# Modulated causal attention, then six local-attention and gated feed-forward layers

A Trainium2 kernel in raw Bass, and a series of changes to it. Each change is traced through the code, then its result is given.

The kernel records instructions into one `Queue` per engine, and `play` later emits them with the `wait_ge` items that the tokens asked for. After the modulation vectors and the folded query-key product are built, `together` interleaves two contexts, each with its own SBUF work places and a `Ring` of four PSUM banks, over the eight batch entries. `causal` runs full causal attention and stores its result to `x1d`; then each of the six layers runs `local` windowed attention and the `feed` block on `xb`. PE does the matmuls and transposes, AC the exponentials and most PSUM copies, DV reductions and elementwise work, GP part of the rotary products, and SP the DMAs. Ordering between engines is by counted semaphores: a producer returns a token, and a place's `free` list holds the tokens that its next writer must wait for.

## The inputs

The reference program's inputs, by name, type and shape:

~~~text
L0_attn_x: float32 [8, 512, 128]
L0_attn_Wq: float32 [128, 1024]
L0_attn_Wk: float32 [128, 1024]
L0_attn_Wv: float32 [128, 1024]
L0_attn_Wo: float32 [1024, 128]
L0_attn_bo: float32 [128]
L0_ffn_Wqkv: float32 [6, 128, 3072]
L0_ffn_q_scale: float32 [6, 64]
L0_ffn_k_scale: float32 [6, 64]
L0_ffn_Wo: float32 [6, 1024, 128]
L0_ffn_ln_g: float32 [6, 128]
L0_ffn_ln_b: float32 [6, 128]
L0_ffn_W1: float32 [6, 128, 682]
L0_ffn_b1: float32 [6, 682]
L0_ffn_W2: float32 [6, 341, 128]
L0_ffn_b2: float32 [6, 128]
L0_c: float32 [8, 128]
L0_wmod: float32 [128, 768]
~~~

## The kernel

This version passes the check below.

~~~python
from contextlib import ExitStack
import numpy as np
import concourse.bass as bass
from concourse import mybir
F32 = mybir.dt.float32
BF16 = mybir.dt.bfloat16
ALU = mybir.AluOpType
ACT = mybir.ActivationFunctionType
AXX = mybir.AxisListType.X
NB = 8
S = 512
D = 128
NH = 16
DH = 64
L = 6
W = 32
NT = S // 128
FF = 341
FP = [128, 128, FF - 256]
NEG = -1e30
LN2 = 0.6931471805599453
V_BO, V_LAYER, V_B1 = 0, 1, 5
V_COLS = 1 + L * 10
class Queue:
    def __init__(self, name, sem):
        self.name, self.sem, self.count, self.items, self.waited = name, sem, 0, [], {}
    def wait(self, *tokens):
        need = {}
        for t in tokens:
            if t is not None and t[1] > need.get(t[0], (None, 0))[1]:
                need[t[0]] = t
        for key, t in need.items():
            if self.waited.get(key, 0) < t[1]:
                self.waited[key] = t[1]
                self.items.append(("wait", t[2], t[1]))
    def do(self, fn, *tokens, signal=True):
        self.wait(*tokens)
        if signal:
            self.count += 1
            self.items.append(("do", fn, self.sem, 1))
            return (self.name, self.count, self.sem)
        self.items.append(("do", fn, None, 0))
        return None
    def dma(self, slot, out, in_, *tokens):
        self.wait(*tokens)
        slot.count += 16
        self.items.append(("do", lambda e: e.dma_start(out, in_), slot.sem, 16))
        return (slot.name, slot.count, slot.sem)
    def play(self, eng):
        for it in self.items:
            if it[0] == "wait":
                eng.wait_ge(it[1], it[2])
            else:
                ins = it[1](eng)
                if it[2] is not None:
                    ins.then_inc(it[2], it[3])
class Slot:
    def __init__(self, name, sem):
        self.name, self.sem, self.count = name, sem, 0
class Place:
    def __init__(self, ap):
        self.ap, self.free = ap, []
class Ring:
    def __init__(self, places):
        self.places, self.at = places, 0
    def take(self):
        p = self.places[self.at % len(self.places)]
        self.at += 1
        return p
def constants():
    f = np.float32
    pos = np.arange(S)
    half = np.arange(0, DH, 2, dtype=f)
    inv = (f(1.0) / np.power(f(10000.0), half / f(DH))).astype(f)
    freqs = (pos.astype(f)[:, None] * inv[None, :]).astype(f).astype(np.float64)
    base = ((half + f(0.4 * DH)) / f(1.4 * DH)).astype(f).astype(np.float64)
    scale = base[None, :] ** ((pos - S // 2) / (W // 2))[:, None]
    cos, sin = np.cos(freqs), np.sin(freqs)
    rows = []
    for s in (8.0 * scale, 1.0 / scale):
        rows.append((np.concatenate([cos * s, cos * s], -1), np.concatenate([-sin * s, sin * s], -1)))
    tab = np.zeros((2, 128, NT, 2, DH), f)
    for qk in range(2):
        for cs in range(2):
            tab[cs, :, :, qk, :] = rows[qk][cs].reshape(NT, 128, DH).transpose(1, 0, 2)
    import ml_dtypes
    bf = ml_dtypes.bfloat16
    p = np.arange(128)[:, None]
    r = np.arange(64)[None, :]
    pw = p % W
    ok = np.where(r < W, pw <= r, (r - W) <= pw)
    first = ok & ~((p < W) & (r < W))
    mp = np.where(ok, 0.0, NEG)
    mp0 = np.where(first, 0.0, NEG)
    maskp = np.stack([np.concatenate([np.tile(mp0, (1, 4)), np.tile(mp, (1, 4))], 1), np.tile(mp, (1, 8))], 1)
    j = np.arange(128)[:, None]
    i = np.arange(160)[None, :]
    maskt = np.tile(np.where((j <= i) & (i <= j + W), 0.0, NEG), (1, 2))
    q = np.arange(128)[:, None]
    k = np.arange(128)[None, :]
    maskaq = np.where(k <= q, 0.0, NEG)
    maskak = np.where(k >= q, 0.0, NEG)
    masks = np.concatenate([maskp.reshape(128, 1024), maskt, maskaq, maskak, np.eye(128)], 1).astype(bf)
    sel = np.repeat(np.eye(8), 128, 1).astype(bf)
    mats = np.concatenate([np.eye(128), np.eye(128) - 1.0 / 128, np.full((128, 128), 1.0 / 128)], 1).astype(f)
    return {"tab": tab.reshape(2, 128, NT * 2 * DH), "masks": masks, "sel": sel, "mats": mats}
def program(nc, xt, wqt, wkt, wv, wo, wqkv, wof, w1, w2, vecs, scl, ct, wmod, tab, masks, sel, mats, out):
    ctx = ExitStack()
    with ctx:
        def sb(name, shape, dt=F32):
            return ctx.enter_context(nc.sbuf_tensor(name, shape, dt))
        def sem(name):
            return ctx.enter_context(nc.semaphore(name))
        PE = Queue("pe", sem("s_pe"))
        AC = Queue("act", sem("s_act"))
        DV = Queue("dve", sem("s_dve"))
        GP = Queue("pool", sem("s_pool"))
        SP = Queue("sync", None)
        def slot(name):
            return Slot(name, sem("s_" + name))
        t_mats = sb("t_mats", [128, 384])
        ident, center, mean = t_mats[:, 0:128], t_mats[:, 128:256], t_mats[:, 256:384]
        t_masks = sb("t_masks", [128, 1024 + 320 + 384], BF16)
        maskp = [t_masks[:, 512 * n:512 * n + 512] for n in range(2)]
        maskt = t_masks[:, 1024:1344]
        maskaq, maskak, identb = (t_masks[:, 1344 + 128 * n:1472 + 128 * n] for n in range(3))
        t_sel = sb("t_sel", [8, 8 * 128], BF16)
        t_tab = [sb(f"t_tab{n}", [128, NT, 2, DH]) for n in range(2)]
        t_rot = [sb(f"t_rot{n}", [128, NT, 2, DH]) for n in range(2)]
        t_scl = sb("t_scl", [128, 2, DH])
        t_vec = sb("t_vec", [128, V_COLS])
        t_mod = sb("t_mod", [128, 6, NB])
        t_ct = sb("t_ct", [128, 3, NB])
        xb = sb("xb", [128, NB, S + 1])
        xn = sb("xn", [128, NB, S])
        wbig = sb("wbig", [128, 3 * 1024])
        wout = sb("wout", [128, 8, 128])
        w1r = sb("w1r", [128, 2 * FF])
        w2r = sb("w2r", [128, 3, 128])
        b1s = sb("b1s", [128, 6])
        class Ctx:
            pass
        C = []
        for n in range(2):
            c = Ctx()
            c.qt = [Place(sb(f"qt{n}{x}", [128, 4, W + S])) for x in "qk"]
            c.qh = [Place(sb(f"qh{n}{x}", [128, 4, W + S], BF16)) for x in "qk"]
            c.v = Place(sb(f"v{n}", [128, NT, 8, 65]))
            c.pt = Ring([Place(sb(f"pt{n}{i}", [128, 8 * 160])) for i in range(2)])
            c.wk = Ring([Place(sb(f"wk{n}{i}", [128, 512])) for i in range(6)])
            c.ot = Place(sb(f"ot{n}", [128, 4, S]))
            c.acc = Place(sb(f"acc{n}", [128, S]))
            c.ngm = Place(sb(f"ngm{n}", [8, S + W], BF16))
            c.sm = Ring([Place(sb(f"sm{n}{i}", [128, 32])) for i in range(12)])
            c.ps = Ring([Place(ctx.enter_context(nc.psum_tensor(f"ps{n}{i}", [128, 512], F32))) for i in range(4)])
            C.append(c)
        def mm(o, l, r, *tokens, start=True, stop=True, signal=False, **kw):
            return PE.do(lambda e: e.matmul(o, l, r, start=start, stop=stop, skip_group_check=True, **kw),
                         *tokens, signal=signal)
        def tr(o, i, idn, *tokens, signal=False):
            return PE.do(lambda e: e.transpose(o, i, idn), *tokens, signal=signal)
        def act(o, i, f, *tokens, **kw):
            return AC.do(lambda e: e.activation(o, i, f, **kw), *tokens)
        def tt(q, o, a, b, op, *tokens):
            return q.do(lambda e: e.tensor_tensor(o, a, b, op), *tokens)
        def ts(q, o, a, s1, s2, o0, o1, *tokens):
            if o1 is None:
                return q.do(lambda e: e.tensor_scalar(o, a, s1, None, o0), *tokens)
            return q.do(lambda e: e.tensor_scalar(o, a, s1, s2, o0, o1), *tokens)
        def copy(q, o, i, *tokens):
            return q.do(lambda e: e.tensor_copy(o, i), *tokens)
        def reduce(o, i, op, *tokens):
            return DV.do(lambda e: e.tensor_reduce(o, i, AXX, op), *tokens)
        def recip(o, i, *tokens):
            return DV.do(lambda e: e.reciprocal(o, i), *tokens)
        def fill(o, value, *tokens):
            return DV.do(lambda e: e.memset(o, value), *tokens)
        def stt(o, a, s, b, o0, o1, *tokens):
            return DV.do(lambda e: e.scalar_tensor_tensor(out=o, in0=a, scalar=s, in1=b, op0=o0, op1=o1), *tokens)
        s_c = slot("const")
        for o, i in ((t_mats[:, :], mats), (t_masks[:, :], masks), (t_sel[:, :], sel),
                     (t_tab[0][:, :, :, :].rearrange("p a b c -> p (a b c)"), tab[0]),
                     (t_tab[1][:, :, :, :].rearrange("p a b c -> p (a b c)"), tab[1]),
                     (t_vec[:, :], vecs), (t_ct[:, 0, :], ct)):
            const_in = SP.dma(s_c, o, i)
        s_x = slot("x")
        for b in range(NB):
            x_in = SP.dma(s_x, xb[:, b, 0:S], xt[b])
        s_wa = slot("wa")
        wqk_in = SP.dma(s_wa, wbig[:, 0:1024].rearrange("p (a c) -> p a c", a=8), wqt.rearrange("(a p) c -> p a c", p=128))
        wqk_in = SP.dma(s_wa, wbig[:, 1024:2048].rearrange("p (a c) -> p a c", a=8), wkt.rearrange("(a p) c -> p a c", p=128))
        wqk_in = wv_in = SP.dma(s_wa, wbig[:, 2048:3072], wv)
        s_wo = slot("wo")
        wo_in = SP.dma(s_wo, wout[:, :, :], wo.rearrange("(a p) c -> p a c", p=128))
        s_wm = slot("wm")
        wmod_t = xn[:, 0, :]
        wm_in = SP.dma(s_wm, xn[:, 0:2, 0:384], wmod.rearrange("p (a c) -> p a c", a=2))
        pads = []
        t_eps = sb("t_eps", [128, 2])
        pads.append(fill(t_eps[:, 0:1], 1e-5))
        pads.append(fill(t_eps[:, 1:2], 10.0 * LN2))
        for c in C:
            for k in range(2):
                for t in (c.qt[k].ap, c.qh[k].ap):
                    pads.append(fill(t[:, :, S:S + W] if k == 0 else t[:, :, 0:W], 0.0))
            pads.append(fill(c.ngm.ap[:, S:S + W], 0.0))
            pads.append(fill(c.v.ap[:, :, :, 64:65], 1.0))
        ready = pads[-1]
        ex = act(t_ct[:, 1, :], t_ct[:, 0, :], ACT.Exp, const_in, ready, scale=-1.0)
        a1 = ts(DV, t_ct[:, 1, :], t_ct[:, 1, :], 1.0, None, ALU.add, None, ex)
        a1 = recip(t_ct[:, 2, :], t_ct[:, 1, :], a1)
        silu = tt(DV, t_ct[:, 1, :], t_ct[:, 0, :], t_ct[:, 2, :], ALU.mult, a1)
        bank = C[0].ps.take()
        for j in range(6):
            pm = mm(bank.ap[:, 8 * j:8 * j + 8], xn[:, j // 3, 128 * (j % 3):128 * (j % 3) + 128], t_ct[:, 1, :],
                    silu, wm_in, start=(j == 0), stop=(j == 5), signal=True)
        mod = copy(DV, t_mod[:, :, :].rearrange("p a b -> p (a b)"), bank.ap[:, 0:48], pm)
        bank.free = [mod]
        for j in (1, 4):
            mod = ts(DV, t_mod[:, j, :], t_mod[:, j, :], 1.0, None, ALU.add, None, mod)
        for j in (2, 5):
            g = t_mod[:, j, :]
            m1 = ts(DV, t_ct[:, 0, :], g, 0.0, None, ALU.is_ge, None, mod)
            m1 = ts(DV, t_ct[:, 0, :], t_ct[:, 0, :], 2.0, -1.0, ALU.mult, ALU.add, m1)
            m2 = ts(DV, t_ct[:, 2, :], g, -1.0, None, ALU.mult, None, m1)
            m2 = tt(DV, t_ct[:, 2, :], t_ct[:, 2, :], g, ALU.max, m2)
            m2 = ts(DV, t_ct[:, 2, :], t_ct[:, 2, :], 0.25, None, ALU.max, None, m2)
            mod = tt(DV, g, t_ct[:, 0, :], t_ct[:, 2, :], ALU.mult, m2)
        mods = mod
        pm_wm = pm
        afold = xn[:, 4:8, :].rearrange("p a b -> p (a b)")
        fold = []
        for g in range(4):
            bank_e, bank_o = C[g % 2].ps.take(), C[g % 2].ps.take()
            for r in range(4):
                h = 4 * g + r
                bk = (bank_e, bank_o)[h % 2]
                rows = slice(64 * (h % 2), 64 * (h % 2) + 64)
                pm = mm(bk.ap[:, 128 * (r // 2):128 * (r // 2) + 128],
                        wbig[rows, 128 * (h // 2):128 * (h // 2) + 128],
                        wbig[rows, 1024 + 128 * (h // 2):1152 + 128 * (h // 2)], wqk_in, *bk.free,
                        signal=True)
            dst = afold[:, 512 * g:512 * g + 512].rearrange("p (a e c) -> p a e c", a=2, e=2)
            for e_, bk in enumerate((bank_e, bank_o)):
                f = act(dst[:, :, e_, :], bk.ap[:, 0:256].rearrange("p (a c) -> p a c", a=2), ACT.Copy, pm, scale=0.125)
                bk.free = [f]
            fold.append(f)
        fold = fold[-1]
        x_ready = {b: x_in for b in range(NB)}
        x_read = {b: [] for b in range(NB)}
        def rsqrt(c, src, dst, tmp, shift, *tokens):
            sc, bi = (2.0 ** 20, t_eps[:, 1:2]) if shift else (1.0, 0.0)
            a = act(tmp, src, ACT.Ln, *tokens, scale=sc)
            a = act(dst, tmp, ACT.Exp, a, scale=-0.5, bias=bi)
            d = tt(DV, tmp, dst, dst, ALU.mult, a)
            d = tt(DV, tmp, tmp, src, ALU.mult, d)
            d = ts(DV, tmp, tmp, -0.5, 1.5, ALU.mult, ALU.add, d)
            return tt(DV, dst, dst, tmp, ALU.mult, d)
        def layernorm(c, src, dst, t_src, *dst_free):
            pc, pv = c.ps.take(), c.ps.take()
            ctr = mm(pc.ap[:, :], center, src, t_src, *pc.free, signal=True)
            wq, wr, wt = c.wk.take(), c.wk.take(), c.wk.take()
            sq = act(wq.ap[:, :], pc.ap[:, :], ACT.Square, ctr, *wq.free)
            var = mm(pv.ap[:, :], mean, wq.ap[:, :], sq, *pv.free, signal=True)
            v = ts(DV, wr.ap[:, :], pv.ap[:, :], 1e-5, None, ALU.add, None, var, *wr.free)
            pv.free = [v]
            r = rsqrt(c, wr.ap[:, :], wq.ap[:, :], wt.ap[:, :], False, v, *wt.free)
            done = tt(DV, dst, pc.ap[:, :], wq.ap[:, :], ALU.mult, r, *dst_free)
            pc.free, wq.free, wr.free, wt.free = [done, sq], [done], [done], [done]
            return done, ctr
        def finish_heads(c, half, o_place, t, o_done):
            bank = c.ps.take()
            for i in range(4):
                p = tr(bank.ap[:, 128 * i:128 * i + 128], o_place.ap[:, 128 * i:128 * i + 128], ident,
                       o_done, *bank.free, signal=(i == 3))
            o_place.free = [p]
            e = act(c.ot.ap[:, :, 128 * t:128 * t + 128], bank.ap[:, :].rearrange("p (a b) -> p a b", a=4), ACT.Copy,
                    p, *c.ot.free)
            bank.free = [e]
            return e
        def project_out(c, b, half, ot_done, w_in, emit):
            bank = c.ps.take()
            for i in range(4):
                p = mm(bank.ap[:, :], wout[:, 4 * half + i, :], c.ot.ap[:, i, :], ot_done, w_in, *bank.free,
                       start=(i == 0), stop=(i == 3), signal=(i == 3))
            c.ot.free = [p]
            if half == 0:
                a = act(c.acc.ap[:, :], bank.ap[:, :], ACT.Copy, p, *c.acc.free)
                bank.free = [a]
                c.acc_done = a
                return p
            s = tt(DV, c.acc.ap[:, :], bank.ap[:, :], c.acc.ap[:, :], ALU.add, p, c.acc_done)
            bank.free = [s]
            c.acc.free = [emit(s)]
            return p
        def v_chunk(c, src, t, wcols, t_src, w_in):
            bank = c.ps.take()
            p = mm(bank.ap[:, :], src[:, 128 * t:128 * t + 128], wbig[:, wcols:wcols + 512], t_src, w_in, *bank.free,
                   signal=True)
            v = act(c.v.ap[:, t, :, 0:64], bank.ap[:, :].rearrange("p (h d) -> p h d", h=8), ACT.Copy,
                    p, ready, *c.v.free)
            bank.free = [v]
            return p, v
        def causal(c, b):
            ht, hh = c.qt[1].ap[:, 0, 0:S], c.qh[1].ap[:, 0, 0:S]
            done, read = layernorm(c, xb[:, b, 0:S], ht, x_ready[b], *c.qt[1].free, *c.qh[1].free)
            hdone = ts(DV, ht, ht, t_mod[:, 1, b:b + 1], t_mod[:, 0, b:b + 1], ALU.mult, ALU.add, done, mods)
            hcast = copy(DV, hh, ht, hdone)
            yield
            last = None
            for half in range(2):
                for t in range(NT):
                    p, v_done = v_chunk(c, ht, t, 2048 + 512 * half, hdone, wv_in)
                c.v.free = []
                yield
                o_half = c.obig
                for g in range(2):
                    yt, yh = c.qt[0].ap, c.qh[0].ap
                    for r in range(4):
                        h = 8 * half + 4 * g + r
                        bank = c.ps.take()
                        p = mm(bank.ap[:, :], afold[:, 128 * h:128 * h + 128], ht, hdone, fold, *bank.free, signal=True)
                        y1 = act(yt[:, r, 0:S], bank.ap[:, :], ACT.Copy, p, *c.qt[0].free)
                        y2 = copy(DV, yh[:, r, 0:S], yt[:, r, 0:S], y1, *c.qh[0].free)
                        bank.free = [y1]
                    c.qt[0].free, c.qh[0].free = [], []
                    yield
                    m = c.sm.take()
                    for i in range(NT):
                        for r in range(4):
                            bank = c.ps.take()
                            n = 128 * (i + 1)
                            mm(bank.ap[:, 0:n], yh[:, r, 128 * i:128 * i + 128], hh[:, 0:n], y2, hcast, *bank.free,
                               start=True, stop=False)
                            p = mm(bank.ap[:, n - 128:n], identb, maskaq, start=False, stop=True, signal=True)
                            mx = reduce(m.ap[:, 4 * i + r:4 * i + r + 1], bank.ap[:, 0:n], ALU.max, p, *m.free)
                            bank.free = [mx]
                        yield
                    c.qh[0].free = [p]
                    bank = c.ps.take()
                    for i in range(NT):
                        p = tr(bank.ap[0:4, 128 * i:128 * i + 128], m.ap[:, 4 * i:4 * i + 4], ident, mx, *bank.free,
                               signal=(i == NT - 1))
                    m.free = [p]
                    ng = act(c.ngm.ap[0:4, 0:S], bank.ap[0:4, :], ACT.Copy, p, *c.ngm.free, scale=-1.0)
                    bank.free = [ng]
                    yield
                    for r in range(4):
                        h8 = 4 * g + r
                        pt = c.pt.take()
                        off = 0
                        offs = []
                        for j in range(NT):
                            n = S - 128 * j
                            bank = c.ps.take()
                            mm(bank.ap[:, 0:n], ht[:, 128 * j:128 * j + 128], yt[:, r, 128 * j:S], y1, hdone,
                               *bank.free, start=True, stop=False)
                            mm(bank.ap[:, 0:n], t_sel[0:4, 128 * r:128 * r + 128], c.ngm.ap[0:4, 128 * j:S], ng,
                               start=False, stop=False)
                            p = mm(bank.ap[:, 0:128], identb, maskak, start=False, stop=True, signal=True)
                            ex = act(pt.ap[:, off:off + n], bank.ap[:, 0:n], ACT.Exp, p, *pt.free)
                            bank.free = [ex]
                            offs.append(off)
                            off += n
                        yield
                        bank = c.ps.take()
                        first = True
                        for i in range(NT):
                            for j in range(i + 1):
                                at = offs[j] + 128 * (i - j)
                                p = mm(bank.ap[:, 65 * i:65 * i + 65], pt.ap[:, at:at + 128], c.v.ap[:, j, h8, :],
                                       ex, v_done, *bank.free, start=first, stop=(i == NT - 1 and j == i),
                                       signal=(i == NT - 1 and j == i))
                                first = False
                        pt.free = [p]
                        rc = c.sm.take()
                        pv = bank.ap[:, 0:260].rearrange("p (a b) -> p a b", a=4)
                        d = recip(rc.ap[:, 0:4], pv[:, :, 64], p, *rc.free)
                        o = tt(DV, o_half.ap[:, :, 64 * r:64 * r + 64], pv[:, :, 0:64],
                               rc.ap[:, 0:4].unsqueeze(2).to_broadcast([128, 4, 64]), ALU.mult, d, *o_half.free, mods, pm_wm)
                        rc.free = [o]
                        bank.free = [o]
                        yield
                    c.qt[0].free = [p]
                    c.ngm.free = [p]
                    c.v.free = [p]
                    for tp in range(2):
                        bank = c.ps.take()
                        for y in range(4):
                            t, i = 2 * tp + y // 2, y % 2
                            p = tr(bank.ap[:, 128 * y:128 * y + 128], o_half.ap[:, t, 128 * i:128 * i + 128], ident, o,
                                   *bank.free, signal=(y == 3))
                        e = act(c.ot.ap[:, 2 * g:2 * g + 2, 256 * tp:256 * tp + 256].rearrange(
                            "p a (t n) -> p t a n", t=2), bank.ap[:, :].rearrange("p (t a n) -> p t a n", t=2, a=2),
                            ACT.Copy, p, *c.ot.free)
                        bank.free = [e]
                    o_half.free = [p]
                c.ot.free = []
                yield
                def emit(s):
                    z = ts(DV, c.acc.ap[:, :], c.acc.ap[:, :], t_vec[:, V_BO:V_BO + 1], t_mod[:, 2, b:b + 1],
                           ALU.add, ALU.mult, s)
                    z = tt(DV, xb[:, b, 0:S], xb[:, b, 0:S], c.acc.ap[:, :], ALU.add, z, read)
                    c.x1 = z
                    return z
                last = project_out(c, b, half, e, wo_in, emit)
                yield
            c.qt[1].free, c.qh[1].free = [last], [last]
            x1 = c.x1
            wp = c.wk.take()
            keep = SP.dma(s_x1[b], x1d[b], xb[:, b, 0:S], x1)
            done, read = layernorm(c, xb[:, b, 0:S], wp.ap[:, :], x1, *wp.free)
            z = fill(xb[64:128, b, 0:1], 0.0, read, keep)
            a = ts(DV, xb[0:64, b, 0:S], wp.ap[0:64, :], t_mod[0:64, 4, b:b + 1], t_mod[0:64, 3, b:b + 1],
                   ALU.mult, ALU.add, done, keep)
            a2 = ts(DV, xb[64:128, b, 1:S + 1], wp.ap[64:128, :], t_mod[64:128, 4, b:b + 1],
                    t_mod[64:128, 3, b:b + 1], ALU.mult, ALU.add, done, z)
            wp.free = [a2]
            x_ready[b] = a2
            kept[b] = keep
            yield
        def local(c, b, li):
            src = xb[:, b, :]
            xt_ = x_ready[b]
            for half in range(2):
                for k in range(2):
                    col = 1024 * k + 512 * half
                    for t in range(NT):
                        bank = c.ps.take()
                        p = mm(bank.ap[:, :], src[:, 128 * t:128 * t + 128], wbig[:, col:col + 512], xt_, c.w_in,
                               *bank.free, signal=True)
                        wn, wu, ww = c.wk.take(), c.wk.take(), c.wk.take()
                        s1, s2, s3 = c.sm.take(), c.sm.take(), c.sm.take()
                        sq = act(ww.ap[:, :], bank.ap[:, :], ACT.Square, p, *ww.free)
                        ss = reduce(s1.ap[:, 0:8], ww.ap[:, :].rearrange("p (h d) -> p h d", h=8), ALU.add, sq, *s1.free)
                        ss = ts(DV, s1.ap[:, 0:8], s1.ap[:, 0:8], 1e-24, None, ALU.max, None, ss)
                        rn = rsqrt(c, s1.ap[:, 0:8], s2.ap[:, 0:8], s3.ap[:, 0:8], True, ss, *s2.free, *s3.free)
                        q3 = lambda a: a.rearrange("p (h d) -> p h d", h=8)
                        n = tt(DV, q3(wn.ap[:, :]), q3(bank.ap[:, :]),
                               s2.ap[:, 0:8].unsqueeze(2).to_broadcast([128, 8, 64]), ALU.mult, rn, *wn.free)
                        bank.free = [n, sq]
                        for s_ in (s1, s2, s3):
                            s_.free = [n]
                        u = tt(DV, q3(wu.ap[:, :]), q3(wn.ap[:, :]),
                               t_rot[0][:, t, k, :].unsqueeze(1).to_broadcast([128, 8, 64]), ALU.mult,
                               n, c.rot, *wu.free)
                        q4 = lambda a: a.rearrange("p (h e d) -> p h e d", h=8, e=2)
                        v = n
                        for e_ in range(2):
                            v = tt(GP, q4(ww.ap[:, :])[:, :, e_, :], q4(wn.ap[:, :])[:, :, 1 - e_, :],
                                   t_rot[1][:, t, k, 32 * e_:32 * e_ + 32].unsqueeze(1).to_broadcast([128, 8, 32]),
                                   ALU.mult, v, ss, c.rot, n)
                        w_ = tt(GP, wu.ap[:, :], wu.ap[:, :], ww.ap[:, :], ALU.add, v, u)
                        wn.free, ww.free = [u, v], [w_]
                        yield
                        bank = c.ps.take()
                        for i in range(4):
                            p = tr(bank.ap[:, 128 * i:128 * i + 128], wu.ap[:, 128 * i:128 * i + 128], ident, w_,
                                   *bank.free, signal=(i == 3))
                        wu.free = [p]
                        o = W if k else 0
                        b3 = bank.ap[:, :].rearrange("p (a b) -> p a b", a=4)
                        e1 = act(c.qt[k].ap[:, :, o + 128 * t:o + 128 * t + 128], b3, ACT.Copy, p, ready, *c.qt[k].free)
                        e2 = copy(DV, c.qh[k].ap[:, :, o + 128 * t:o + 128 * t + 128],
                                  c.qt[k].ap[:, :, o + 128 * t:o + 128 * t + 128], e1, ready, *c.qh[k].free)
                        bank.free = [e1]
                    c.qt[k].free, c.qh[k].free = [], []
                qk32, qk16 = e1, e2
                for t in range(NT):
                    p, v_done = v_chunk(c, src, t, 2048 + 512 * half, xt_, c.w_in)
                c.v.free = []
                x_read[b] = [p]
                yield
                m = c.sm.take()
                for tp in range(2):
                    be, bo = c.ps.take(), c.ps.take()
                    for bk in (be, bo):
                        mm(bk.ap[:, :], identb, maskp[tp], *bk.free, start=True, stop=False)
                    for tq in range(2):
                        t = 2 * tp + tq
                        for i in range(4):
                            for e_, bk in enumerate((be, bo)):
                                rows = slice(64 * e_, 64 * e_ + 64)
                                for g in range(4):
                                    o = 256 * tq + 64 * i
                                    last = tq == 1 and i == 3 and g == 3
                                    p = mm(bk.ap[32 * g:32 * g + 32, o:o + 64],
                                           c.qh[0].ap[rows, i, 128 * t + 32 * g:128 * t + 32 * g + 32],
                                           c.qh[1].ap[rows, i, 128 * t + 32 * g:128 * t + 32 * g + 64], qk16,
                                           start=False, stop=last, signal=last,
                                           tile_position=(64 * e_, 32 * g))
                    for e_, bk in enumerate((be, bo)):
                        mx = reduce(m.ap[:, 16 * tp:16 * tp + 16].rearrange("p (t e i) -> p t e i", t=2, e=2)[:, :, e_, :],
                                    bk.ap[:, :].rearrange("p (t i r) -> p t i r", t=2, i=4), ALU.max, p, *m.free)
                        bk.free = [mx]
                    yield
                c.qh[0].free, c.qh[1].free = [p], [p]
                bank = c.ps.take()
                for t in range(NT):
                    p = tr(bank.ap[0:8, 128 * t:128 * t + 128], m.ap[:, 8 * t:8 * t + 8], ident, mx, *bank.free,
                           signal=(t == NT - 1))
                m.free = [p]
                ng = act(c.ngm.ap[:, 0:S], bank.ap[0:8, :], ACT.Copy, p, *c.ngm.free, scale=-1.0)
                bank.free = [ng]
                yield
                prev = None
                for t in range(NT):
                    pt = c.pt.take()
                    exps = {}
                    for pair in range(2):
                        banks = (c.ps.take(), c.ps.take())
                        for bk in banks:
                            mm(bk.ap[:, 0:320], identb, maskt, *bk.free, start=True, stop=False)
                        for e_, bk in enumerate(banks):
                            for y in range(2):
                                r = 4 * e_ + 2 * pair + y
                                mm(bk.ap[:, 160 * y:160 * y + 160], t_sel[0:8, 128 * r:128 * r + 128],
                                   c.ngm.ap[:, 128 * t:128 * t + 160], ng, start=False, stop=False)
                        for y in range(2):
                            for e_, bk in enumerate(banks):
                                rows = slice(64 * e_, 64 * e_ + 64)
                                i = 2 * pair + y
                                p = mm(bk.ap[:, 160 * y:160 * y + 160],
                                       c.qt[1].ap[rows, i, W + 128 * t:W + 128 * t + 128],
                                       c.qt[0].ap[rows, i, 128 * t:128 * t + 160], qk32,
                                       start=False, stop=(y == 1), signal=(y == 1))
                        for e_, bk in enumerate(banks):
                            r = 4 * e_ + 2 * pair
                            ex = act(pt.ap[:, 160 * r:160 * r + 320], bk.ap[:, 0:320], ACT.Exp, p, *pt.free)
                            bk.free = [ex]
                        yield
                    banks = (c.ps.take(), c.ps.take())
                    for e_, bk in enumerate(banks):
                        for i in range(4):
                            r = 4 * e_ + i
                            h8 = 2 * i + e_
                            p = mm(bk.ap[:, 65 * i:65 * i + 65], pt.ap[:, 160 * r:160 * r + 128],
                                   c.v.ap[:, t, h8, :], ex, v_done, *bk.free, start=(i == 0),
                                   stop=(i == 3), signal=(i == 3))
                    if prev is not None:
                        for e_, bk in enumerate(banks):
                            for i in range(4):
                                r = 4 * e_ + i
                                h8 = 2 * i + e_
                                p = mm(bk.ap[0:32, 65 * i:65 * i + 65],
                                       prev.ap[96:128, 160 * r + 128:160 * r + 160], c.v.ap[96:128, t - 1, h8, :],
                                       start=False, stop=(i == 3), signal=(i == 3), tile_position=(96, 0))
                        prev.free = [p]
                    prev = pt
                    wo_ = c.wk.take()
                    for e_, bk in enumerate(banks):
                        rc = c.sm.take()
                        pv = bk.ap[:, 0:260].rearrange("p (a b) -> p a b", a=4)
                        d = recip(rc.ap[:, 0:4], pv[:, :, 64], p, *rc.free)
                        o = tt(DV, wo_.ap[:, :].rearrange("p (i e d) -> p i e d", i=4, e=2)[:, :, e_, :], pv[:, :, 0:64],
                               rc.ap[:, 0:4].unsqueeze(2).to_broadcast([128, 4, 64]), ALU.mult, d, *wo_.free)
                        rc.free = [o]
                        bk.free = [o]
                    yield
                    e = finish_heads(c, half, wo_, t, o)
                prev.free = [p]
                c.qt[0].free, c.qt[1].free, c.ngm.free, c.v.free = [p], [p], [p], [p]
                c.ot.free = []
                def emit(s):
                    a = tt(DV, xb[0:64, b, 0:S], xb[0:64, b, 0:S], c.acc.ap[0:64, :], ALU.add, s, xt_, *x_read[b])
                    a = tt(DV, xb[64:128, b, 1:S + 1], xb[64:128, b, 1:S + 1], c.acc.ap[64:128, :], ALU.add, s)
                    c.x1 = a
                    return a
                last = project_out(c, b, half, e, c.wo_in, emit)
                wo_read.append(last)
                yield
            done, read = layernorm(c, xb[:, b, 0:S], xn[:, b, :], c.x1, *xn_free[b])
            x_ready[b], x_read[b] = c.x1, [read]
            xn_ready[b] = done
            yield
        def feed(c, b, li):
            us = []
            for j in range(3):
                n = FP[j]
                ba, bg = c.ps.take(), c.ps.take()
                mm(ba.ap[0:n, :], w1r[:, 128 * j:128 * j + n], xn[:, b, :], xn_ready[b], c.w1_in, *ba.free)
                p = mm(bg.ap[0:n, :], w1r[:, FF + 128 * j:FF + 128 * j + n], xn[:, b, :], *bg.free, signal=True)
                g, u = c.wk.take(), c.wk.take()
                ge = act(g.ap[0:n, :], bg.ap[0:n, :], ACT.Gelu, p, c.b1_in, *g.free, bias=b1s[0:n, 3 + j:4 + j])
                ud = stt(u.ap[0:n, :], ba.ap[0:n, :], b1s[0:n, j:j + 1], g.ap[0:n, :], ALU.add, ALU.mult, ge, *u.free)
                bg.free, ba.free, g.free = [ge], [ud], [ud]
                us.append((u, ud))
                yield
            xn_free[b] = [p]
            bank = c.ps.take()
            for j in range(3):
                n = FP[j]
                p = mm(bank.ap[:, :], w2r[0:n, j, :], us[j][0].ap[0:n, :], us[j][1], c.w2_in, *bank.free,
                       start=(j == 0), stop=(j == 2), signal=(j == 2))
                us[j][0].free = [p]
            us[0][0].free = us[1][0].free = us[2][0].free = [p]
            w2_read.append(p)
            b2 = t_vec[:, V_LAYER + 10 * li + 2:V_LAYER + 10 * li + 3]
            a = stt(xb[0:64, b, 0:S], bank.ap[0:64, :], b2[0:64, :], xb[0:64, b, 0:S], ALU.add, ALU.add, p,
                    x_ready[b], *x_read[b])
            a = stt(xb[64:128, b, 1:S + 1], bank.ap[64:128, :], b2[64:128, :], xb[64:128, b, 1:S + 1],
                    ALU.add, ALU.add, p)
            bank.free = [a]
            x_ready[b] = a
            x_read[b] = []
            yield
        def together(works):
            live = [(lambda ws: (y for w in ws for y in w))(ws) for ws in works]
            step = 0
            while live:
                for g in list(live):
                    try:
                        next(g)
                    except StopIteration:
                        live.remove(g)
        s_x1 = [slot(f"x1_{b}") for b in range(NB)]
        x1d = nc.dram_tensor("x1_keep", [NB, 128, S], F32).ap()
        kept = {}
        xn_free = {b: [] for b in range(NB)}
        xn_ready = {}
        for n, c in enumerate(C):
            c.n = n
            c.obig = Place(xn[:, 2 * n:2 * n + 2, :].rearrange("p a (b d) -> p (a b) d", b=2))
        together([[causal(C[n], b) for b in range(n, NB, 2)] for n in range(2)])
        fold_read = [PE_last for PE_last in [(PE.name, PE.count, PE.sem)]]
        for b in range(NB):
            xn_free[b] = list(fold_read)
        s_w1, s_w2, s_scl = slot("w1"), slot("w2"), slot("scl")
        wo_read, w2_read = [], []
        rot = None
        b1d = None
        for li in range(L):
            big_free = fold_read if li == 0 else qkv_read
            w_in = SP.dma(s_wa, wbig[:, :], wqkv[li], *big_free)
            wo_in2 = SP.dma(s_wo, wout[:, :, :], wof[li].rearrange("(a p) c -> p a c", p=128), *big_free)
            scl_in = SP.dma(s_scl, t_scl[:, :, :].rearrange("p a b -> p (a b)"), scl[li], rot)
            w1_in = SP.dma(s_w1, w1r[:, :], w1[li], *w2_read, b1d)
            for j in range(3):
                w2_in = SP.dma(s_w2, w2r[0:FP[j], j, :], w2[li, 128 * j:128 * j + FP[j], :], *w2_read)
            r1 = tt(GP, t_rot[0][:, :, :, :], t_tab[0][:, :, :, :],
                    t_scl[:, :, :].unsqueeze(1).to_broadcast([128, NT, 2, DH]), ALU.mult, scl_in, const_in, *big_free)
            for e_ in range(2):
                rot = tt(GP, t_rot[1][:, :, :, 32 * e_:32 * e_ + 32], t_tab[1][:, :, :, 32 * e_:32 * e_ + 32],
                         t_scl[:, :, 32 * (1 - e_):32 * (1 - e_) + 32].unsqueeze(1).to_broadcast([128, NT, 2, 32]),
                         ALU.mult, r1)
            bank = C[0].ps.take()
            vl = V_LAYER + 10 * li
            for k in range(2):
                for j in range(3):
                    n = FP[j]
                    pb = mm(bank.ap[0:n, 3 * k + j:3 * k + j + 1], w1r[:, FF * k + 128 * j:FF * k + 128 * j + n],
                            t_vec[:, vl + 1:vl + 2], w1_in, *bank.free, start=(k == 0 and j == 0), stop=True,
                            signal=True)
            for k in range(2):
                tt(DV, b1s[:, 3 * k:3 * k + 2], bank.ap[:, 3 * k:3 * k + 2], t_vec[:, vl + 4 + 3 * k:vl + 6 + 3 * k],
                   ALU.add, pb, *w2_read)
                b1d = tt(DV, b1s[0:FP[2], 3 * k + 2:3 * k + 3], bank.ap[0:FP[2], 3 * k + 2:3 * k + 3],
                         t_vec[0:FP[2], vl + 6 + 3 * k:vl + 7 + 3 * k], ALU.add)
            bank.free = [b1d]
            w1s = ts(DV, w1r[:, :], w1r[:, :], t_vec[:, vl:vl + 1], None, ALU.mult, None, b1d)
            for c in C:
                c.w_in, c.wo_in, c.rot, c.w1_in, c.b1_in, c.w2_in = w_in, wo_in2, rot, w1s, b1d, w2_in
            wo_read.clear()
            together([[local(C[n], b, li) for b in range(n, NB, 2)] for n in range(2)])
            qkv_read = [(PE.name, PE.count, PE.sem), (GP.name, GP.count, GP.sem), (DV.name, DV.count, DV.sem)]
            w2_read.clear()
            together([[feed(C[n], b, li) for b in range(n, NB, 2)] for n in range(2)])
            b1d = w2_read[-1]
        s_out, s_x1r = slot("out"), slot("x1r")
        for b in range(NB):
            back = SP.dma(s_x1r, xn[:, b, :], x1d[b], kept[b], *xn_free[b])
        for b in range(NB):
            z = stt(xn[0:64, b, :], xb[0:64, b, 0:S], t_mod[0:64, 5, b:b + 1], xn[0:64, b, :], ALU.mult, ALU.add,
                    back, x_ready[b])
            z = stt(xn[64:128, b, :], xb[64:128, b, 1:S + 1], t_mod[64:128, 5, b:b + 1], xn[64:128, b, :],
                    ALU.mult, ALU.add)
            o = SP.dma(s_out, out[b], xn[:, b, :], z)
        SP.wait(o)
        block = ctx.enter_context(nc.Block())
        @block.sync
        def _(e):
            SP.play(e)
        @block.tensor
        def _(e):
            PE.play(e)
        @block.scalar
        def _(e):
            AC.play(e)
        @block.vector
        def _(e):
            DV.play(e)
        @block.gpsimd
        def _(e):
            GP.play(e)
def kernel(**inputs):
    import concourse.bacc as _bacc
    from concourse.bass_utils import run_bass_kernel_spmd as _run
    a = {k: np.asarray(v) for k, v in inputs.items()}
    f = np.float32
    vecs = np.zeros((128, V_COLS), f)
    vecs[:, V_BO] = a["L0_attn_bo"]
    for li in range(L):
        o = V_LAYER + 10 * li
        vecs[:, o] = a["L0_ffn_ln_g"][li]
        vecs[:, o + 1] = a["L0_ffn_ln_b"][li]
        vecs[:, o + 2] = a["L0_ffn_b2"][li]
        for k in range(2):
            for j in range(3):
                vecs[0:FP[j], o + 4 + 3 * k + j] = a["L0_ffn_b1"][li][FF * k + 128 * j:FF * k + 128 * j + FP[j]]
    scl = np.concatenate([a["L0_ffn_q_scale"], a["L0_ffn_k_scale"]], 1)
    arrays = {
        "xt": a["L0_attn_x"].transpose(0, 2, 1),
        "wqt": a["L0_attn_Wq"].T, "wkt": a["L0_attn_Wk"].T, "wv": a["L0_attn_Wv"], "wo": a["L0_attn_Wo"],
        "wqkv": a["L0_ffn_Wqkv"], "wof": a["L0_ffn_Wo"], "w1": a["L0_ffn_W1"], "w2": a["L0_ffn_W2"],
        "vecs": vecs, "scl": np.broadcast_to(scl[:, None, :], (L, 128, 2 * DH)), "ct": a["L0_c"].T, "wmod": a["L0_wmod"],
    }
    arrays.update(constants())
    arrays = {k: np.ascontiguousarray(v) for k, v in arrays.items()}
    nc = _bacc.Bacc("TRN2", target_bir_lowering=False, num_devices=1)
    args = {k: nc.dram_tensor(k, v.shape, mybir.dt.from_np(v.dtype), kind="ExternalInput").ap() for k, v in arrays.items()}
    args["out"] = nc.dram_tensor("out", (NB, 128, S), F32, kind="ExternalOutput").ap()
    program(nc, **args)
    r = _run(nc, [arrays], core_ids=[0])
    return r.results[0]["out"].transpose(0, 2, 1)
~~~

## The check

Each version is built for the chip and then run in the instruction-level simulator with its race detector on. The run must end, and the outputs must be finite and agree with the reference within bounds. A version can fail by a data race (a PSUM bank conflict among them), a semaphore race, a deadlock, NaN or inf, wrong values, a read of memory that it has not written, or a refusal by the build. The simulator fills memory that was never written with NaN and refuses most reads of bytes that still belong to an earlier tile.

## Change 1, to the kernel above

~~~diff
--- before.py
+++ after.py
@@ -83,8 +83,6 @@
     for qk in range(2):
         for cs in range(2):
             tab[cs, :, :, qk, :] = rows[qk][cs].reshape(NT, 128, DH).transpose(1, 0, 2)
-    import ml_dtypes
-    bf = ml_dtypes.bfloat16
     p = np.arange(128)[:, None]
     r = np.arange(64)[None, :]
     pw = p % W
@@ -100,8 +98,8 @@
     k = np.arange(128)[None, :]
     maskaq = np.where(k <= q, 0.0, NEG)
     maskak = np.where(k >= q, 0.0, NEG)
-    masks = np.concatenate([maskp.reshape(128, 1024), maskt, maskaq, maskak, np.eye(128)], 1).astype(bf)
-    sel = np.repeat(np.eye(8), 128, 1).astype(bf)
+    masks = np.concatenate([maskp.reshape(128, 1024), maskt, maskaq, maskak, np.eye(128)], 1).astype(f)
+    sel = np.repeat(np.eye(8), 128, 1).astype(f)
     mats = np.concatenate([np.eye(128), np.eye(128) - 1.0 / 128, np.full((128, 128), 1.0 / 128)], 1).astype(f)
     return {"tab": tab.reshape(2, 128, NT * 2 * DH), "masks": masks, "sel": sel, "mats": mats}
 def program(nc, xt, wqt, wkt, wv, wo, wqkv, wof, w1, w2, vecs, scl, ct, wmod, tab, masks, sel, mats, out):
@@ -178,7 +176,9 @@
         def stt(o, a, s, b, o0, o1, *tokens):
             return DV.do(lambda e: e.scalar_tensor_tensor(out=o, in0=a, scalar=s, in1=b, op0=o0, op1=o1), *tokens)
         s_c = slot("const")
-        for o, i in ((t_mats[:, :], mats), (t_masks[:, :], masks), (t_sel[:, :], sel),
+        st_masks = C[0].qt[0].ap.rearrange("p a b -> p (a b)")[:, 0:1728]
+        st_sel = C[1].qt[0].ap.rearrange("p a b -> p (a b)")[0:8, 0:1024]
+        for o, i in ((t_mats[:, :], mats), (st_masks, masks), (st_sel, sel),
                      (t_tab[0][:, :, :, :].rearrange("p a b c -> p (a b c)"), tab[0]),
                      (t_tab[1][:, :, :, :].rearrange("p a b c -> p (a b c)"), tab[1]),
                      (t_vec[:, :], vecs), (t_ct[:, 0, :], ct)):
@@ -206,6 +206,9 @@
             pads.append(fill(c.ngm.ap[:, S:S + W], 0.0))
             pads.append(fill(c.v.ap[:, :, :, 64:65], 1.0))
         ready = pads[-1]
+        def tables(name):
+            AC.do(lambda e: e.preload_act_table_set(name), signal=False)
+        tables("natural_log_exp_and_others")
         ex = act(t_ct[:, 1, :], t_ct[:, 0, :], ACT.Exp, const_in, ready, scale=-1.0)
         a1 = ts(DV, t_ct[:, 1, :], t_ct[:, 1, :], 1.0, None, ALU.add, None, ex)
         a1 = recip(t_ct[:, 2, :], t_ct[:, 1, :], a1)
@@ -661,7 +664,9 @@
             for c in C:
                 c.w_in, c.wo_in, c.rot, c.w1_in, c.b1_in, c.w2_in = w_in, wo_in2, rot, w1s, b1d, w2_in
             wo_read.clear()
+            tables("natural_log_exp_and_others")
             together([[local(C[n], b, li) for b in range(n, NB, 2)] for n in range(2)])
+            tables("gelu_and_others")
             qkv_read = [(PE.name, PE.count, PE.sem), (GP.name, GP.count, GP.sem), (DV.name, DV.count, DV.sem)]
             w2_read.clear()
             together([[feed(C[n], b, li) for b in range(n, NB, 2)] for n in range(2)])
~~~

The change makes `masks` and `sel` float32 in DRAM, sends their DMAs to views of `C[0].qt[0]` and `C[1].qt[0]`, and adds activation-table preloads to the `AC` queue. Two things are to be checked: whether `t_masks` and `t_sel` hold their constants before any matmul reads them, and whether the staging DMAs are ordered against the pad fills of the same `qt[0]` bytes.

`maskp`, `maskt`, `maskaq`, `maskak` and `identb` are views of `t_masks`. The DMA list now names `st_masks` and `st_sel` as destinations, and no line of this version writes `t_masks` or `t_sel`. The matmuls on `identb`, `maskaq` and `t_sel` therefore read bytes that were never written, but the first of them stand inside `causal`, behind the fold and the projections.

`C[0].qt[0]` is `[128, 4, W + S]`, so each of its four rows is 544 floats, and `st_masks` covers flat columns 0 to 1727. The pad fill `t[:, :, S:S + W]` writes columns 512–543, 1056–1087, 1600–1631 and 2144–2175; the first three runs lie inside `st_masks`. `st_sel` covers columns 0 to 1023 on eight partitions of `C[1].qt[0]` and meets its pad at 512–543.

`SP.dma(s_c, o, i)` carries no token. The pad fills carry none either, and the one into `C[0].qt[0]` is the third DV item. `const_in` is awaited by `ex` on AC, which holds back no fill. The two writes of `qt0q` are unordered, and they sit near the heads of their queues, so this race is met before the unwritten reads.

Verdict: it fails with a data race.

Result: the version failed with a data race.

~~~text
RaceCondition: Single-core race (core 0)
WRITE(qt0q) without proper synchronization with prior op WRITE(qt0q) which is DVE instruction #3, but this WRITE is only synchronized with DVE instructions through #0. The current op is SDMA packets on HWDGE queue of SP (qSPDynamicHW) engines 0,1,2,3,4,5,6,7,8,9,10,11,12,13,14,15 (#1 on engine 0).
Prior Instruction I-56769 : DVE Memset out=[dt.float32@qt0q_set+512:[[2176, 128], [544, 4], [1, 32]]] mode=Const constant=0  update:S[s_dve]++1
Current Instruction I-53 :  SP DMACopy out=[dt.float32@qt0q_set:[[2176, 128], [1, 1728]]] in=[dt.float32@masks_set:[[1728, 128], [1, 1728]]] queue=qSPDynamicHW mode=Copy oob_is_err=True cce_op=AluOpType.bypass single_packet=False ant_dge_precooked=True  update:S[s_const]+=16
~~~

## Change 2, to the kernel above

~~~diff
--- before.py
+++ after.py
@@ -189,7 +189,7 @@
         s_wa = slot("wa")
         wqk_in = SP.dma(s_wa, wbig[:, 0:1024].rearrange("p (a c) -> p a c", a=8), wqt.rearrange("(a p) c -> p a c", p=128))
         wqk_in = SP.dma(s_wa, wbig[:, 1024:2048].rearrange("p (a c) -> p a c", a=8), wkt.rearrange("(a p) c -> p a c", p=128))
-        wqk_in = wv_in = SP.dma(s_wa, wbig[:, 2048:3072], wv)
+        wv_in = SP.dma(s_wa, wbig[:, 2048:3072], wv)
         s_wo = slot("wo")
         wo_in = SP.dma(s_wo, wout[:, :, :], wo.rearrange("(a p) c -> p a c", p=128))
         s_wm = slot("wm")
@@ -321,8 +321,8 @@
                         bank = c.ps.take()
                         p = mm(bank.ap[:, :], afold[:, 128 * h:128 * h + 128], ht, hdone, fold, *bank.free, signal=True)
                         y1 = act(yt[:, r, 0:S], bank.ap[:, :], ACT.Copy, p, *c.qt[0].free)
-                        y2 = copy(DV, yh[:, r, 0:S], yt[:, r, 0:S], y1, *c.qh[0].free)
-                        bank.free = [y1]
+                        y2 = copy(DV, yh[:, r, 0:S], bank.ap[:, :], p, *c.qh[0].free)
+                        bank.free = [y1, y2]
                     c.qt[0].free, c.qh[0].free = [], []
                     yield
                     m = c.sm.take()
@@ -408,7 +408,7 @@
             c.qt[1].free, c.qh[1].free = [last], [last]
             x1 = c.x1
             wp = c.wk.take()
-            keep = SP.dma(s_x1[b], x1d[b], xb[:, b, 0:S], x1)
+            keep = SP.dma(s_x1, x1d[b], xb[:, b, 0:S], x1)
             done, read = layernorm(c, xb[:, b, 0:S], wp.ap[:, :], x1, *wp.free)
             z = fill(xb[64:128, b, 0:1], 0.0, read, keep)
             a = ts(DV, xb[0:64, b, 0:S], wp.ap[0:64, :], t_mod[0:64, 4, b:b + 1], t_mod[0:64, 3, b:b + 1],
@@ -461,9 +461,8 @@
                         o = W if k else 0
                         b3 = bank.ap[:, :].rearrange("p (a b) -> p a b", a=4)
                         e1 = act(c.qt[k].ap[:, :, o + 128 * t:o + 128 * t + 128], b3, ACT.Copy, p, ready, *c.qt[k].free)
-                        e2 = copy(DV, c.qh[k].ap[:, :, o + 128 * t:o + 128 * t + 128],
-                                  c.qt[k].ap[:, :, o + 128 * t:o + 128 * t + 128], e1, ready, *c.qh[k].free)
-                        bank.free = [e1]
+                        e2 = copy(DV, c.qh[k].ap[:, :, o + 128 * t:o + 128 * t + 128], b3, p, ready, *c.qh[k].free)
+                        bank.free = [e1, e2]
                     c.qt[k].free, c.qh[k].free = [], []
                 qk32, qk16 = e1, e2
                 for t in range(NT):
@@ -613,7 +612,7 @@
                         next(g)
                     except StopIteration:
                         live.remove(g)
-        s_x1 = [slot(f"x1_{b}") for b in range(NB)]
+        s_x1 = slot("x1")
         x1d = nc.dram_tensor("x1_keep", [NB, 128, S], F32).ap()
         kept = {}
         xn_free = {b: [] for b in range(NB)}
~~~

The change drops the `wv` load from `wqk_in`, gives all `x1d` stores one semaphore slot, and makes the `qh` copies read PSUM directly. Two things are to be checked: whether each wait on the shared `s_wa` and `s_x1` semaphores proves that the transfer it names has landed, and whether `AC` and `DV` are kept from reading one PSUM bank at the same time.

Three loads add 16 each to `s_wa`, and `wqk_in` now stands for 32 of 48. PE has already waited for `wm_in`, whose DMA follows them on SP and spans 128 partitions, so all 16 engines post. The Trainium skill's DMA page says such an increment lands only after that engine's earlier writes, so `wqt` and `wkt` are in. `s_x1` has no such cover: the stores of `b` 0 and 1 can be in flight together, and `keep` at 16 can be filled from both. That fault sits at the end of `causal`.

In the projection loop, `y1` on AC and `y2` on DV both wait for `p` and both read `bank.ap[:, :]`, a whole 2 KiB bank over 128 partitions. Context 0 has taken one bank for `mod`, four for the fold, two for `layernorm` and four for `v_chunk`; the twelfth take is `ps03`.

Neither read waits for the other, and `bank.free = [y1, y2]` binds only the next PE writer. The PSUM page counts two reads of one bank and quadrant as a collision. This pair comes well before any `x1d` store.

Verdict: it fails with a data race.

Result: the version failed with a data race.

~~~text
PsumBankConflict: PSUM bank conflict (core 0): Activation READ(ps03) and the earlier DVE READ(ps03) both use PSUM bank 3, partitions 0-31, and nothing orders them: the earlier instruction is DVE instruction #49 and engine Activation is only synchronized with DVE instructions through #47. Two engines may not access one 2048-byte PSUM bank within the same 32-partition quadrant at the same time, reads included and whether or not their bytes overlap (here partitions 0-127 on DVE and 0-127 on Activation): the bank is one single-ported RAM per partition and the hardware does not arbitrate. On trn2 the NEFF runs to completion and NRT reports TRAINIUM_NC_ERROR_TYPE_PSUM_COLLISION (NRT_EXEC_COMPLETED_WITH_ERR, code 1004), a colliding read can return corrupted data and a colliding Activation or DVE write is mostly dropped; measured for every pairing of a PE write, an Activation read or write and a DVE read or write in one block, clean across quadrants and across banks. Order the two with a semaphore wait, or put them on different banks. (neuron-cc's scheduler fences such pairs, in a pass concourse does not run; Tile serializes the accesses to each PSUM bank.)
[cut]
~~~

## Change 3, to the kernel above

~~~diff
--- before.py
+++ after.py
@@ -189,7 +189,7 @@
         s_wa = slot("wa")
         wqk_in = SP.dma(s_wa, wbig[:, 0:1024].rearrange("p (a c) -> p a c", a=8), wqt.rearrange("(a p) c -> p a c", p=128))
         wqk_in = SP.dma(s_wa, wbig[:, 1024:2048].rearrange("p (a c) -> p a c", a=8), wkt.rearrange("(a p) c -> p a c", p=128))
-        wqk_in = wv_in = SP.dma(s_wa, wbig[:, 2048:3072], wv)
+        wv_in = SP.dma(s_wa, wbig[:, 2048:3072], wv)
         s_wo = slot("wo")
         wo_in = SP.dma(s_wo, wout[:, :, :], wo.rearrange("(a p) c -> p a c", p=128))
         s_wm = slot("wm")
@@ -197,8 +197,8 @@
         wm_in = SP.dma(s_wm, xn[:, 0:2, 0:384], wmod.rearrange("p (a c) -> p a c", a=2))
         pads = []
         t_eps = sb("t_eps", [128, 2])
-        pads.append(fill(t_eps[:, 0:1], 1e-5))
-        pads.append(fill(t_eps[:, 1:2], 10.0 * LN2))
+        pads.append(DV.do(lambda e: e.memset(t_eps[:, 0:1], 1e-5)))
+        pads.append(DV.do(lambda e: e.memset(t_eps[:, 1:2], 10.0 * LN2)))
         for c in C:
             for k in range(2):
                 for t in (c.qt[k].ap, c.qh[k].ap):
~~~

The change lets `wqk_in` name the `wkt` load rather than the later `wv` load on `s_wa`, and writes the two `t_eps` fills as direct `DV.do` lambdas. Two things are to be checked: whether each deferred memset still addresses its own `t_eps` column, and whether the fold matmuls' wait on `wqk_in` proves that `wqt` and `wkt` are wholly in `wbig`.

Each new lambda names `t_eps` and literal columns and values: `t_eps[:, 0:1]` with `1e-5`, `t_eps[:, 1:2]` with `10.0 * LN2`. `t_eps` is bound once in `program` and `LN2` once in the module, and no loop variable appears. When `play` calls the lambdas, each fills its own column. `DV.do` still signals, so the two fills remain DV counts 1 and 2.

`s_wa` receives 16 from each of `wqt`, `wkt` and `wv`, and `wqk_in` names 32. With three transfers in flight, 32 alone could be a mixture of all three. The PE queue, however, holds the six `wmod` matmuls ahead of the fold, and they wait for `wm_in`, the only 16 on `s_wm`.

That DMA is issued on SP after all three loads. Its outer dimension is 128 on both sides, as theirs is, so k = 16 for each. The Trainium skill's DMA page states that a semaphore increment lands only after every earlier write of its engine. Sixteen increments on `s_wm` therefore prove `wqt` and `wkt` on all 16 engines. `v_chunk` waits for `wv_in`, the full 48.

Verdict: it passes the check.

Result: the version passed the check.

## Change 4, to the kernel above

This one passes the check and is taken as given; a later change starts from it.

~~~diff
--- before.py
+++ after.py
@@ -202,13 +202,13 @@
         for c in C:
             for k in range(2):
                 for t in (c.qt[k].ap, c.qh[k].ap):
-                    pads.append(fill(t[:, :, S:S + W] if k == 0 else t[:, :, 0:W], 0.0))
-            pads.append(fill(c.ngm.ap[:, S:S + W], 0.0))
-            pads.append(fill(c.v.ap[:, :, :, 64:65], 1.0))
+                    pads.append(DV.do(lambda e, t=t, k=k: e.memset(t[:, :, S:S + W] if k == 0 else t[:, :, 0:W], 0.0)))
+            pads.append(DV.do(lambda e, c=c: e.memset(c.ngm.ap[:, S:S + W], 0.0)))
+            pads.append(DV.do(lambda e, c=c: e.memset(c.v.ap[:, :, :, 64:65], 1.0)))
         ready = pads[-1]
         ex = act(t_ct[:, 1, :], t_ct[:, 0, :], ACT.Exp, const_in, ready, scale=-1.0)
         a1 = ts(DV, t_ct[:, 1, :], t_ct[:, 1, :], 1.0, None, ALU.add, None, ex)
-        a1 = recip(t_ct[:, 2, :], t_ct[:, 1, :], a1)
+        a1 = DV.do(lambda e: e.reciprocal(t_ct[:, 2, :], t_ct[:, 1, :]), a1)
         silu = tt(DV, t_ct[:, 1, :], t_ct[:, 0, :], t_ct[:, 2, :], ALU.mult, a1)
         bank = C[0].ps.take()
         for j in range(6):
~~~

## Change 5, on top of change 4

~~~diff
--- before.py
+++ after.py
@@ -197,8 +197,8 @@
         wm_in = SP.dma(s_wm, xn[:, 0:2, 0:384], wmod.rearrange("p (a c) -> p a c", a=2))
         pads = []
         t_eps = sb("t_eps", [128, 2])
-        pads.append(fill(t_eps[:, 0:1], 1e-5))
-        pads.append(fill(t_eps[:, 1:2], 10.0 * LN2))
+        pads.append(DV.do(lambda e: e.memset(t_eps[:, 0:1], 1e-5)))
+        pads.append(DV.do(lambda e: e.memset(t_eps[:, 1:2], 10.0 * LN2)))
         for c in C:
             for k in range(2):
                 for t in (c.qt[k].ap, c.qh[k].ap):
@@ -208,7 +208,7 @@
         ready = pads[-1]
         ex = act(t_ct[:, 1, :], t_ct[:, 0, :], ACT.Exp, const_in, ready, scale=-1.0)
         a1 = ts(DV, t_ct[:, 1, :], t_ct[:, 1, :], 1.0, None, ALU.add, None, ex)
-        a1 = DV.do(lambda e: e.reciprocal(t_ct[:, 2, :], t_ct[:, 1, :]), a1)
+        a1 = recip(t_ct[:, 2, :], t_ct[:, 1, :], a1)
         silu = tt(DV, t_ct[:, 1, :], t_ct[:, 0, :], t_ct[:, 2, :], ALU.mult, a1)
         bank = C[0].ps.take()
         for j in range(6):
@@ -333,7 +333,8 @@
                             mm(bank.ap[:, 0:n], yh[:, r, 128 * i:128 * i + 128], hh[:, 0:n], y2, hcast, *bank.free,
                                start=True, stop=False)
                             p = mm(bank.ap[:, n - 128:n], identb, maskaq, start=False, stop=True, signal=True)
-                            mx = reduce(m.ap[:, 4 * i + r:4 * i + r + 1], bank.ap[:, 0:n], ALU.max, p, *m.free)
+                            mx = DV.do(lambda e, bank=bank, n=n, i=i, r=r: e.tensor_reduce(
+                                m.ap[:, 4 * i + r:4 * i + r + 1], bank.ap[:, 0:n], AXX, ALU.max), p, *m.free)
                             bank.free = [mx]
                         yield
                     c.qh[0].free = [p]
@@ -375,26 +376,20 @@
                         pt.free = [p]
                         rc = c.sm.take()
                         pv = bank.ap[:, 0:260].rearrange("p (a b) -> p a b", a=4)
-                        d = recip(rc.ap[:, 0:4], pv[:, :, 64], p, *rc.free)
-                        o = tt(DV, o_half.ap[:, :, 64 * r:64 * r + 64], pv[:, :, 0:64],
-                               rc.ap[:, 0:4].unsqueeze(2).to_broadcast([128, 4, 64]), ALU.mult, d, *o_half.free, mods, pm_wm)
+                        d = DV.do(lambda e, rc=rc, pv=pv: e.reciprocal(rc.ap[:, 0:4], pv[:, :, 64]), p, *rc.free)
+                        o = tt(DV, o_half.ap[:, :, 64 * h8:64 * h8 + 64], pv[:, :, 0:64],
+                               rc.ap[:, 0:4].unsqueeze(2).to_broadcast([128, 4, 64]), ALU.mult, d, *o_half.free)
                         rc.free = [o]
                         bank.free = [o]
                         yield
                     c.qt[0].free = [p]
                     c.ngm.free = [p]
-                    c.v.free = [p]
-                    for tp in range(2):
-                        bank = c.ps.take()
-                        for y in range(4):
-                            t, i = 2 * tp + y // 2, y % 2
-                            p = tr(bank.ap[:, 128 * y:128 * y + 128], o_half.ap[:, t, 128 * i:128 * i + 128], ident, o,
-                                   *bank.free, signal=(y == 3))
-                        e = act(c.ot.ap[:, 2 * g:2 * g + 2, 256 * tp:256 * tp + 256].rearrange(
-                            "p a (t n) -> p t a n", t=2), bank.ap[:, :].rearrange("p (t a n) -> p t a n", t=2, a=2),
-                            ACT.Copy, p, *c.ot.free)
-                        bank.free = [e]
-                    o_half.free = [p]
+                c.v.free = [p]
+                o_half.free = []
+                for t in range(NT):
+                    pl = Place(o_half.ap[:, t, :])
+                    e = finish_heads(c, half, pl, t, o)
+                    o_half.free += pl.free
                 c.ot.free = []
                 yield
                 def emit(s):
@@ -408,9 +403,9 @@
             c.qt[1].free, c.qh[1].free = [last], [last]
             x1 = c.x1
             wp = c.wk.take()
-            keep = SP.dma(s_x1[b], x1d[b], xb[:, b, 0:S], x1)
+            keep = SP.dma(s_x1, x1d[b], xb[:, b, 0:S], x1)
             done, read = layernorm(c, xb[:, b, 0:S], wp.ap[:, :], x1, *wp.free)
-            z = fill(xb[64:128, b, 0:1], 0.0, read, keep)
+            z = DV.do(lambda e: e.memset(xb[64:128, b, 0:1], 0.0), read, keep)
             a = ts(DV, xb[0:64, b, 0:S], wp.ap[0:64, :], t_mod[0:64, 4, b:b + 1], t_mod[0:64, 3, b:b + 1],
                    ALU.mult, ALU.add, done, keep)
             a2 = ts(DV, xb[64:128, b, 1:S + 1], wp.ap[64:128, :], t_mod[64:128, 4, b:b + 1],
@@ -432,7 +427,8 @@
                         wn, wu, ww = c.wk.take(), c.wk.take(), c.wk.take()
                         s1, s2, s3 = c.sm.take(), c.sm.take(), c.sm.take()
                         sq = act(ww.ap[:, :], bank.ap[:, :], ACT.Square, p, *ww.free)
-                        ss = reduce(s1.ap[:, 0:8], ww.ap[:, :].rearrange("p (h d) -> p h d", h=8), ALU.add, sq, *s1.free)
+                        ss = DV.do(lambda e, s1=s1, ww=ww: e.tensor_reduce(
+                            s1.ap[:, 0:8], ww.ap[:, :].rearrange("p (h d) -> p h d", h=8), AXX, ALU.add), sq, *s1.free)
                         ss = ts(DV, s1.ap[:, 0:8], s1.ap[:, 0:8], 1e-24, None, ALU.max, None, ss)
                         rn = rsqrt(c, s1.ap[:, 0:8], s2.ap[:, 0:8], s3.ap[:, 0:8], True, ss, *s2.free, *s3.free)
                         q3 = lambda a: a.rearrange("p (h d) -> p h d", h=8)
@@ -551,7 +547,7 @@
                     for e_, bk in enumerate(banks):
                         rc = c.sm.take()
                         pv = bk.ap[:, 0:260].rearrange("p (a b) -> p a b", a=4)
-                        d = recip(rc.ap[:, 0:4], pv[:, :, 64], p, *rc.free)
+                        d = DV.do(lambda e, rc=rc, pv=pv: e.reciprocal(rc.ap[:, 0:4], pv[:, :, 64]), p, *rc.free)
                         o = tt(DV, wo_.ap[:, :].rearrange("p (i e d) -> p i e d", i=4, e=2)[:, :, e_, :], pv[:, :, 0:64],
                                rc.ap[:, 0:4].unsqueeze(2).to_broadcast([128, 4, 64]), ALU.mult, d, *wo_.free)
                         rc.free = [o]
@@ -613,14 +609,14 @@
                         next(g)
                     except StopIteration:
                         live.remove(g)
-        s_x1 = [slot(f"x1_{b}") for b in range(NB)]
+        s_x1 = slot("x1")
         x1d = nc.dram_tensor("x1_keep", [NB, 128, S], F32).ap()
         kept = {}
         xn_free = {b: [] for b in range(NB)}
         xn_ready = {}
         for n, c in enumerate(C):
             c.n = n
-            c.obig = Place(xn[:, 2 * n:2 * n + 2, :].rearrange("p a (b d) -> p (a b) d", b=2))
+            c.obig = Place(sb(f"ob{n}", [128, NT, 512]))
         together([[causal(C[n], b) for b in range(n, NB, 2)] for n in range(2)])
         fold_read = [PE_last for PE_last in [(PE.name, PE.count, PE.sem)]]
         for b in range(NB):
~~~

The change inlines several vector calls as lambdas, gives each context its own `ob` tensor holding eight heads, moves the output transposes after both groups, and shares one `s_x1` slot. Two things are to be checked: whether `ob0` and `ob1` fit in SBUF beside the other tensors, and whether each deferred `tensor_reduce` in `causal` writes the `m` that its own group took.

Per partition, the shared tensors take 69,756 bytes: `xb` 16,416, `xn` 16,384, `wbig` 12,288, and 24,668 for the rest with `t_eps`. Each context takes 69,824: `qt` 17,408, `qh` 8,704, `v` 8,320, `pt` 10,240, `wk` 12,288, `ot` 8,192, `acc` 2,048, `ngm` 1,088 and `sm` 1,536. Together that is 209,404. The Trainium skill's SBUF page gives 224 KiB less 16 KiB of DMA scratch, 212,992 bytes, which leaves at most 3,588. `sb(f"ob{n}", [128, NT, 512])` needs 4 × 512 × 4 = 8,192 bytes, so the first of them, `ob0`, cannot be placed. `xn` keeps its full size although `obig` has left it.

The `tensor_reduce` lambda in `causal` binds `bank`, `n`, `i` and `r` but not `m`. A group takes one `m` and four `rc` from a ring of 12, so the four groups of one `b` hold different places, and at `play` all their reduces would use the last. The shared `s_x1` also lets two stores in flight fill one wait. Both faults belong to `causal`, and the allocation stands before the `together` call that records it.

Verdict: the build refuses it.

Result: the version was refused by the build.

~~~text
AssertionError: ran out of SBUF while allocating tensor ob0 (dt.float32[128, 4, 512]); need 8192B, have 3384B (base=225960, top=229344)
  line 718, in kernel: program(nc, **args)
  line 619, in program: c.obig = Place(sb(f"ob{n}", [128, NT, 512]))
  line 111, in sb: return ctx.enter_context(nc.sbuf_tensor(name, shape, dt))
~~~

## Change 6, to the kernel above

~~~diff
--- before.py
+++ after.py
@@ -490,8 +490,9 @@
                                            start=False, stop=last, signal=last,
                                            tile_position=(64 * e_, 32 * g))
                     for e_, bk in enumerate((be, bo)):
-                        mx = reduce(m.ap[:, 16 * tp:16 * tp + 16].rearrange("p (t e i) -> p t e i", t=2, e=2)[:, :, e_, :],
-                                    bk.ap[:, :].rearrange("p (t i r) -> p t i r", t=2, i=4), ALU.max, p, *m.free)
+                        mx = DV.do(lambda e, e_=e_, bk=bk, tp=tp: e.tensor_reduce(
+                            m.ap[:, 16 * tp:16 * tp + 16].rearrange("p (t e i) -> p t e i", t=2, e=2)[:, :, e_, :],
+                            bk.ap[:, :].rearrange("p (t i r) -> p t i r", t=2, i=4), AXX, ALU.max), p, *m.free)
                         bk.free = [mx]
                     yield
                 c.qh[0].free, c.qh[1].free = [p], [p]
@@ -551,7 +552,7 @@
                     for e_, bk in enumerate(banks):
                         rc = c.sm.take()
                         pv = bk.ap[:, 0:260].rearrange("p (a b) -> p a b", a=4)
-                        d = recip(rc.ap[:, 0:4], pv[:, :, 64], p, *rc.free)
+                        d = DV.do(lambda e, rc=rc, pv=pv: e.reciprocal(rc.ap[:, 0:4], pv[:, :, 64]), p, *rc.free)
                         o = tt(DV, wo_.ap[:, :].rearrange("p (i e d) -> p i e d", i=4, e=2)[:, :, e_, :], pv[:, :, 0:64],
                                rc.ap[:, 0:4].unsqueeze(2).to_broadcast([128, 4, 64]), ALU.mult, d, *wo_.free)
                         rc.free = [o]
@@ -613,14 +614,14 @@
                         next(g)
                     except StopIteration:
                         live.remove(g)
-        s_x1 = [slot(f"x1_{b}") for b in range(NB)]
+        s_x1 = slot("x1")
         x1d = nc.dram_tensor("x1_keep", [NB, 128, S], F32).ap()
         kept = {}
         xn_free = {b: [] for b in range(NB)}
         xn_ready = {}
         for n, c in enumerate(C):
             c.n = n
-            c.obig = Place(xn[:, 2 * n:2 * n + 2, :].rearrange("p a (b d) -> p (a b) d", b=2))
+            c.obig = Place(sb(f"ob{n}", [128, NT, 512]))
         together([[causal(C[n], b) for b in range(n, NB, 2)] for n in range(2)])
         fold_read = [PE_last for PE_last in [(PE.name, PE.count, PE.sem)]]
         for b in range(NB):
~~~

The change inlines a `tensor_reduce` and a reciprocal in `local` as lambdas, shares one `s_x1` slot among the `x1d` stores, and moves `obig` from `xn` to new `ob` tensors. Two things are to be checked: whether each deferred `tensor_reduce` writes the `m` that its own half took, and whether `ob0` and `ob1` fit in SBUF beside the other tensors.

The `tensor_reduce` lambda in `local` binds `e_`, `bk` and `tp` as defaults, while `m` is looked up when `play` runs. `m` is taken once per half, and a half takes 24 + 1 + 8 = 33 places from a ring of 12, so the halves hold different places. At `play` the first half's maxima would go to the second half's `m`, while the `tr` calls read the place they were given at recording. That is a fault, but it belongs to the layers.

Per partition, the shared tensors with `t_eps` take 69,756 bytes, and each of the two contexts takes 69,824, in all 209,404. The Trainium skill's SBUF page leaves 224 KiB less 16 KiB of DMA scratch, 212,992 bytes, so at most 3,588 remain. `sb(f"ob{n}", [128, NT, 512])` asks for 4 × 512 × 4 = 8,192, and `ob0` does not fit.

`causal` also still writes `s_x1[b]`, while `s_x1` is now one `Slot`, which has no indexing. The allocation loop stands before the `together` call that first enters `causal`, so `ob0` stops the build first.

Verdict: the build refuses it.

Result: the version was refused by the build.

~~~text
AssertionError: ran out of SBUF while allocating tensor ob0 (dt.float32[128, 4, 512]); need 8192B, have 3384B (base=225960, top=229344)
  line 723, in kernel: program(nc, **args)
  line 624, in program: c.obig = Place(sb(f"ob{n}", [128, NT, 512]))
  line 111, in sb: return ctx.enter_context(nc.sbuf_tensor(name, shape, dt))
~~~
